# Two transformer layers: distance-biased conditioned attention, then masked attention, with MLPs

A Trainium2 kernel in raw Bass, and a series of changes to it. Each change is traced through the code, then its result is given.

The kernel runs N = 2 * B passes, one per layer and batch element; each engine has its own program, and counted semaphores order the engines. In a pass PE computes scores, DVE shifts them (with Pool in the first layer), PE transposes them, ACT takes exponentials into a ring, and `attend` or `attend_heads` multiplies them by `v_ext` in `pv_bank`. ACT copies that product out, PE transposes it back to tokens, and DVE divides by the sum in column HD and writes `attn`. Projections and MLP pieces rotate through `dense_bank` between the attention steps, guarded by `bank_free` and `piece_ready`. Passes of the second layer take either a per-head path over the last 128 keys or the general path, and both are built.

## The inputs

The reference program's inputs, by name, type and shape:

~~~text
x: float32 [8, 512, 256]
cond_1024: float32 [8, 256]
mask_BxS_bf1: bool [8, 512]
mask_BxS_bk0: bool [8, 512]
L0_cond_torus_dist: float32 [1, 512, 512]
L0_cond_ln1_g: float32 [256]
L0_cond_ln1_b: float32 [256]
L0_cond_Wqkv: float32 [256, 768]
L0_cond_Wout: float32 [256, 256]
L0_cond_torus_scale: float32 [16]
L0_cond_ln2_g: float32 [256]
L0_cond_ln2_b: float32 [256]
L0_cond_W1: float32 [256, 1024]
L0_cond_b1: float32 [1024]
L0_cond_W2: float32 [1024, 256]
L0_cond_b2: float32 [256]
L0_cond_Wt: float32 [256, 512]
L0_cond_bt: float32 [512]
L1_cond_qkv_w: float32 [256, 768]
L1_cond_proj_w: float32 [256, 256]
L1_cond_proj_b: float32 [256]
L1_cond_fc1_w: float32 [256, 1024]
L1_cond_fc1_b: float32 [1024]
L1_cond_fc2_w: float32 [1024, 256]
L1_cond_fc2_b: float32 [256]
L1_cond_ada1_w: float32 [256, 256]
L1_cond_ada1_b: float32 [256]
L1_cond_ada2_w: float32 [256, 1536]
L1_cond_ada2_b: float32 [1536]
~~~

## The kernel

This version passes the check below. Parts that the changes do not touch are left out, as marked.

~~~python
from contextlib import ExitStack
import concourse.bass as bass
from concourse import mybir
ALU = mybir.AluOpType
ACT = mybir.ActivationFunctionType
F32 = mybir.dt.float32
F32R = mybir.dt.float32r
U8 = mybir.dt.uint8
I32 = mybir.dt.int32
P = 128
EPS = 1e-5
PAD = 1e30
QUERY_SCALE = (-0.25, 0.25)
def build(nc, d, out):
    B, L, D = d["x"].shape
    H = d["L0_cond_torus_scale"].shape[0]
    F = d["L0_cond_W1"].shape[1]
    HD = D // H
    TT = L // P
    DC = D // P
    FCH = F // P
    HG = 4
    G = H // HG
    SLOT = P // HG
    KROWS = 4 * HD
    UNITS = 2 * H
    HALF = L // 2
    GQ = 2 * G
    TILES = 2 * UNITS
    RING = 6
    EARLY = L - P
    ROWS_LOADED = 9 * 16
    N = 2 * B
    DENSE = 3
    assert HD == 16 and TT == 4 and DC == 2 and G == 4 and FCH == 8
    FIRST = {0: [("v", 0)], 1: [("v", 1)], 2: [("t3", 0), ("t3", 1)], 4: [("v", 2)], 5: [("v", 3), ("t1", 0)],
             6: [("t1", 1)], 7: [("wout", 0)], 8: [("wout", 1)], 9: [("wout", 2)], 10: [("wout", 3)],
             11: [("qk", 0)], 12: [("qk", 1)], 13: [("qk", 2)], 14: [("qk", 3)], 15: [("t2", 0), ("t2", 1)],
             17: [("up", 0), ("up", 1), ("up", 2), ("up", 3)], 21: [("up", 4), ("up", 5), ("up", 6), ("up", 7)],
             27: [("down", 0)], 30: [("down", 1)], 32: [("down", 2)], 35: [("down", 3)]}
    STEPS = UNITS + 5
    FIRST_DOWN = {25: (0, 2), 26: (2, 5), 27: (5, 8), 28: (8, 12), 29: (12, 14), 30: (14, 17), 31: (17, 20),
                  32: (20, 24), 33: (24, 26), 34: (26, 29), 35: (29, 32)}
    FIRST_NORM = {2: ("stats", 0), 4: ("norm", 0), 11: ("stats", 1), 13: ("norm", 1)}
    ADD_BIAS = {14: 0, 15: 1, 16: 2, 17: 3}
    HEADS = {0: [("v", 3)], 1: [("t3", 0), ("t3", 1)],
# ... lines 47 to 50 left out
    HEAD_STEPS = H + 3
    HEADS_DOWN = {12: (0, 6), 13: (6, 12), 14: (12, 17), 15: (17, 21), 16: (21, 25), 17: (25, 28), 18: (28, 32)}
    HEADS_NORM = {0: ("norm", 1, range(2)), 1: ("norm", 1, range(2, TT)), 3: ("stats", 0),
                  5: ("norm", 0, range(2)), 6: ("norm", 0, range(2, TT))}
    ANY = {0: [("v", 0), ("v", 1)], 1: [("t3", 0), ("t3", 1)], 2: [("v", 2), ("v", 3)], 3: [("t1", 0), ("t1", 1)],
           4: [("wout", 0)], 5: [("wout", 1)], 6: [("wout", 2)], 7: [("wout", 3)], 9: [("qk", 0)],
           11: [("qk", 1)], 12: [("qk", 2)], 13: [("qk", 3)], 14: [("t2", 0), ("t2", 1)],
           17: [("up", 0), ("up", 1)], 19: [("up", 2), ("up", 3)], 21: [("up", 4), ("up", 5)],
           23: [("up", 6), ("up", 7)], 26: [("down", 0)], 28: [("down", 1)], 30: [("down", 2)], 32: [("down", 3)]}
    ANY_DOWN = {25 + n: (4 * n, 4 * n + 4) for n in range(FCH)}
    ANY_NORM = {2: ("norm", 1), 8: ("stats", 0), 10: ("norm", 0)}
    ATTEND = 7
    OUT = 8
    TOKENS = 9
    DIVIDE = 10
    TURN = 2
    FRONT = ("t1", "qk")
    BACK = ("t3", "wout", "t2", "up", "down")
    def bias_by_act(u):
        return u % 4 == 3
    def pass_of(piece, n):
        m = n - 1 if piece[0] in BACK else n + 1 if piece[0] in FRONT else n
        return m if 0 <= m < N else None
    def listed(table, n):
        return [(p, pass_of(p, n)) for k in sorted(table) for p in table[k] if pass_of(p, n) is not None]
    PLACE = []
    for second in (HEADS, ANY):
        order = listed(FIRST, -1)
# ... lines 79 to 83 left out
    def place(piece, n):
        return PLACE[chosen["any"]][piece, n]
    def pieces(table, k, n):
        return [(p, pass_of(p, n)) for p in table.get(k, []) if pass_of(p, n) is not None]
    with ExitStack() as ctx:
        def sb(name, shape, dt=F32):
            return ctx.enter_context(nc.sbuf_tensor(name, shape, dt))
        def ps(name):
            return ctx.enter_context(nc.psum_tensor(name, [P, L], F32))
        def sem(name):
            return ctx.enter_context(nc.semaphore(name))
        def dram(name, shape, dt=F32):
            return nc.dram_tensor(name, shape, dt, kind="Internal").ap()
        x_mid = dram("x_mid", (B, L, D))
        qk_halves = dram("qk_halves", (N, 2, 2, D, L))
        mod_rows = dram("mod_rows", (B, 4 * D))
        flags = dram("flags", (1, 1), I32)
        score = ctx.enter_context(nc.psum_tensor("score", [P, 2, L], F32))
        score_bank = [score[:, i, :] for i in range(2)]
        head_scores = score[:, :, :].rearrange("p a b -> p (a b)").rearrange("p (t k) -> p t k", t=TT)[:, :, HALF - P:HALF]
        turned_bank = [ps(f"turned{i}") for i in range(2)]
        pv_bank = ps("pv")
        token_bank = pv_bank[:, HALF:L]
        dense_bank = [ps(f"dense{i}") for i in range(DENSE)]
        w_qkv = sb("w_qkv", [P, 2, DC, 3 * D], F32R)
        w_out = sb("w_out", [P, 2, DC, D], F32R)
        w_up = sb("w_up", [P, 2, DC, F], F32R)
        w_down = sb("w_down", [P, FCH, D])
        up_bias = sb("up_bias", [P, FCH])
        down_bias = sb("down_bias", [P, D])
        out_bias = sb("out_bias", [P, D])
        ident = sb("ident", [P, P])
        minus_half = sb("minus_half", [P, TT])
        scale = sb("scale", [P, H])
        dist = sb("dist", [P, TT, L])
        ln1_gb = sb("ln1_gb", [P, 2, DC])
        ln2_gb = sb("ln2_gb", [P, 2, DC])
# ... lines 121 to 194 left out
        def bank_free(eng, piece, n):
            if place(piece, n) >= DENSE:
                eng.wait_ge(s[f"dense_used{place(piece, n) % DENSE}"], place(piece, n) // DENSE)
        def piece_read(eng, piece, n):
            eng.wait_ge(s[f"dense_used{place(piece, n) % DENSE}"], place(piece, n) // DENSE + 1)
        def piece_ready(eng, piece, n):
            eng.wait_ge(s["dense_ready"], place(piece, n) + 1)
# ... lines 202 to 225 left out
        def _(sp):
# ... lines 227 to 290 left out
            def prologue():
# ... lines 292 to 322 left out
                load_group(0, 1)
                sp.wait_ge(s["mod_ready"], 1)
                sp.dma_start(mod_rows, mod_out).then_inc(s["mod_stored"], 16)
                sp.wait_ge(s["flag_ready"], 1)
# ... lines 327 to 378 left out
            def epilogue():
                store_y(N - 2)
                load_res(N - 1)
                load_mod(N - 1)
                store_y(N - 1)
                sp.wait_ge(s["y_stored"], 16 * N)
            run(sp, prologue, turn, epilogue)
        @block.gpsimd
        def _(pool):
# ... lines 388 to 401 left out
            def subtract_max(n, u):
                for i in range(2):
                    t = 2 * u + i
                    pool.wait_ge(s["scores_used"], TILES * n + t + 1)
                    ins = pool.tensor_scalar(shifted[:, u % 3, i, :], shifted[:, u % 3, i, :], -1.0,
                                             row_max[:, t % 6:t % 6 + 1], ALU.mult, ALU.add)
                ins.then_inc(s["shifted_ready"], 1)
            def mask(m):
                pool.wait_ge(s["mask_loaded"], 16 * m + 16)
# ... lines 411 to 414 left out
            def value_mask(m):
                pool.wait_ge(s["probs_used"], GQ * m)
                pool.wait_ge(s["col_loaded"], 16 * (m - B) + 16)
                pool.tensor_copy(mask_colf[:, :], mask_col[:, :]).then_inc(s["col_ready"], 1)
# ... lines 419 to 434 left out
            def prologue():
                pool.memset(ident[:, :], 0.0).then_inc(s["pool_consts"], 1)
                pool.memset(minus_half[:, :], -0.5).then_inc(s["pool_consts"], 1)
                pool.wait_ge(s["pool_consts"], 1)
                pool.affine_select(out=ident[:, :], in_=ident[:, :], compare_op=ALU.not_equal, fill=1.0, base=0,
                                   pattern=[[-1, P]], channel_multiplier=1).then_inc(s["pool_consts"], 1)
                pool.wait_ge(s["pool_consts"], 3)
                pool.memset(q_rows[KROWS:KROWS + 1, :, :, :].bitcast(F32), 1.0).then_inc(s["ones_set"], 1)
                pool.wait_ge(s["ones_set"], 1)
                mask(0)
                inverse_std(0, 0)
                pool.wait_ge(s["dist_loaded"], 32)
                pool.wait_ge(s["down_loaded"], 48)
# ... lines 448 to 483 left out
            def epilogue():
                back(N - 1)
                inverse_std(N - 1, 1)
            run(pool, prologue, turn, epilogue)
        @block.tensor
        def _(pe):
# ... lines 490 to 500 left out
            def down_chunks(m, first, last):
                for i, c in (divmod(x, FCH) for x in range(first, last)):
                    piece = ("down", i)
                    if i == 0 and c == 0:
                        for last_up in range(DENSE):
                            piece_read(pe, ("up", FCH - 1 - last_up), m)
                        pe.wait_ge(s["down_loaded"], 48 if m < B else 96)
                    if c == 0:
                        bank_free(pe, piece, m)
                    mm = pe.matmul(bank_of(piece, m)[:, 0:D], hidden[:, c, P * i:P * i + P],
                                   w_down[:, c, :], start=(c == 0), stop=(c == FCH - 1))
                    if c == FCH - 1:
                        mm.then_inc(s["dense_ready"], 1)
            def dense(piece, m):
                name, i = piece
                if name == "down":
                    return
                bank = bank_of(piece, m)
                tokens = slice(P * i, P * i + P)
                every = slice(0, L)
                part = 1 + m // B
                if name == "t1":
                    if m < B:
                        pe.wait_ge(s["norm_ready0"], m + 1)
                    else:
                        pe.wait_ge(s["x_loaded"], 16 * m + 16)
                elif name == "qk" and i == 0:
                    pe.wait_ge(s["qkv_split"], 1 if m < B else 1 + DC)
                    halves_ready(pe, "t1", m)
                elif name == "t3":
                    pe.wait_ge(s["attn_ready"], GQ * m + GQ)
                elif name == "wout" and i == 0:
                    pe.wait_ge(s["out_split"], part)
                    halves_ready(pe, "t3", m)
                elif name == "t2":
                    if m < B:
                        pe.wait_ge(s["norm_ready1"], m + 1)
                    else:
                        pe.wait_ge(s["mid_ready"], m - B + 1)
                elif name == "up" and i == 0:
                    pe.wait_ge(s["up_split"], part)
                    halves_ready(pe, "t2", m)
                bank_free(pe, piece, m)
                if name == "t1":
                    mm = transposes(bank, x_norm if m < B else x_in_t, i)
                elif name == "qk":
                    col = D * (i % 2) + P * (i // 2)
                    mm = products(bank[:, :], [(halves(w_qkv, c, slice(col, col + P)), halves(feat_a, c, every))
                                               for c in range(DC)])
                elif name == "v":
                    mm = products(bank[:, 0:D], [(halves(feat_a, c, tokens), halves(w_qkv, c, slice(2 * D, 3 * D)))
                                                 for c in range(DC)])
                elif name == "t3":
                    mm = transposes(bank, attn, i)
                elif name == "wout":
                    mm = products(bank[:, 0:D], [(halves(feat_m, c, tokens), halves(w_out, c, slice(0, D)))
                                                 for c in range(DC)])
                elif name == "t2":
                    mm = transposes(bank, x_norm if m < B else x_res, i)
                else:
                    mm = products(bank[:, :], [(halves(w_up, c, tokens), halves(feat_m, c, every))
                                               for c in range(DC)])
                mm.then_inc(s["dense_ready"], 1)
# ... lines 564 to 576 left out
            def turn_unit(n, u):
                pe.wait_ge(s["shifted_ready"], UNITS * n + u + 1)
                for pair in range(2):
                    z = 2 * u + pair
                    if n > 0 or z > 1:
                        pe.wait_ge(s["probs_ready"], TILES * n + z - 1)
                    for kk in range(2):
                        kt = 2 * pair + kk
                        for i in range(2):
                            mm = pe.transpose(turned_bank[z % 2][:, HALF * kk + P * i:HALF * kk + P * i + P],
                                              shifted[:, u % 3, i, P * kt:P * kt + P], ident[:, :])
                    mm.then_inc(s["turned_ready"], 1)
            def attend(n, gq):
                if gq == 0:
                    for t in range(TT):
                        piece_read(pe, ("v", t), n)
                    if n >= B:
                        pe.wait_ge(s["vmask_ready"], n - B + 1)
                pe.wait_ge(s["probs_ready"], TILES * n + 8 * gq + 8)
                if n > 0 or gq > 0:
                    pe.wait_ge(s["attn_ready"], GQ * n + gq)
                for kt in range(TT):
                    for j in range(HG):
                        mm = pe.matmul(pv_bank[SLOT * j:SLOT * j + SLOT, 0:HALF],
                                       v_ext[:, kt, HG * (gq // 2) + j, :],
                                       probs[:, (4 * gq + j) % RING, kt, :], start=(kt == 0), stop=(kt == TT - 1),
                                       skip_group_check=True)
                mm.then_inc(s["probs_used"], 1)
            def to_tokens(n, gq):
                pe.wait_ge(s["head_out_ready"], GQ * n + gq + 1)
                for i in range(2):
                    mm = pe.transpose(token_bank[:, P * i:P * i + P], head_out[:, gq % 2, P * i:P * i + P],
                                      ident[:, :])
                mm.then_inc(s["token_ready"], 1)
            def head_scores_of(n, h):
                g, j = h // HG, h % HG
                if j == 0:
                    rows_loaded(n, g)
                pe.wait_ge(s["scores_used"], TILES * n + TT * h)
                for t in range(TT):
                    mm = pe.matmul(score[:, t // 2, HALF * (t % 2):HALF * (t % 2) + HALF],
                                   q_rows[:, g % 2, j, P * t:P * t + P], k_rows[:, g % 2, j, L - HALF:L],
                                   start=True, stop=True)
                mm.then_inc(s["scores_ready"], TT)
            def turn_head(n, h):
                pe.wait_ge(s["scores_used"], TILES * n + TT * h + TT)
                pe.wait_ge(s["probs_ready"], TILES * n + (TT * (h - 1) if n > B or h > 0 else 0))
                for t in range(TT):
                    mm = pe.transpose(turned_bank[h % 2][:, P * t:P * t + P],
                                      shifted[:, h % 3, 0, P * t:P * t + P], ident[:, :])
                mm.then_inc(s["turned_ready"], TT)
            def attend_heads(n, g):
                if g == 0:
                    piece_read(pe, ("v", TT - 1), n)
                    pe.wait_ge(s["vmask_ready"], n - B + 1)
                pe.wait_ge(s["probs_ready"], TILES * n + TT * HG * (g + 1))
                pe.wait_ge(s["attn_ready"], GQ * n + 2 * g)
                for j in range(HG):
                    mm = pe.matmul(pv_bank[SLOT * j:SLOT * j + SLOT, :], v_ext[:, TT - 1, HG * g + j, :],
                                   head_probs[:, (HG * g + j) % RING, :], start=True, stop=True,
                                   skip_group_check=True)
                mm.then_inc(s["probs_used"], 2)
            def heads_to_tokens(n, g):
                pe.wait_ge(s["head_out_ready"], GQ * n + 2 * g + 2)
                for t in range(TT):
                    mm = pe.transpose(pv_bank[:, P * t:P * t + P], all_out[:, P * t:P * t + P], ident[:, :])
                mm.then_inc(s["token_ready"], 2)
            def prologue():
                pe.wait_ge(s["cond_loaded"], 16 * 6)
                pe.wait_ge(s["cond_ready"], 1)
                for c in range(4):
                    for k in range(DC):
                        mm = pe.matmul(token_bank[:, B * c:B * c + B], w_t[:, k, P * c:P * c + P], cond_g[:, k, :],
                                       start=(k == 0), stop=(k == DC - 1))
                mm.then_inc(s["tp_ready"], 1)
                pe.wait_ge(s["pool_consts"], 3)
                for piece, m in listed(FIRST, -1):
                    dense(piece, m)
                pe.wait_ge(s["ada_loaded"], 16 * 4)
                for c in range(DC):
                    for k in range(DC):
                        mm = pe.matmul(pv_bank[:, B * c:B * c + B], ada1[:, k, P * c:P * c + P], cond_t[:, k, :],
                                       start=(k == 0), stop=(k == DC - 1))
                mm.then_inc(s["ada1_ready"], 1)
                pe.wait_ge(s["early_ready"], 1)
                pe.transpose(turned_bank[1][0:1, 0:B], early_max[:, :], ident[0:B, 0:B]).then_inc(s["early_turned"], 1)
                pe.wait_ge(s["silu_ready"], DC)
                for c in range(3):
                    for k in range(DC):
                        mm = pe.matmul((score_bank[0], score_bank[1], turned_bank[0])[c][0:B, :], u_t[:, k, :],
                                       ada2[:, k, L * c:L * c + L], start=(k == 0), stop=(k == DC - 1))
                    mm.then_inc(s["ada_ready"], 1)
                pe.wait_ge(s["ada_step"], 3)
                pe.wait_ge(s["flag_step"], 1)
                pe.wait_ge(s["value_ones"], 1)
                pe.wait_ge(s["ones_set"], 1)
            def turn(n):
                if n >= B and not chosen["any"]:
                    for k in range(HEAD_STEPS):
                        if k < H:
                            head_scores_of(n, k)
                        if 1 <= k <= H:
                            turn_head(n, k - 1)
                        if k >= 5 and (k - 5) % HG == 0:
                            attend_heads(n, (k - 5) // HG)
                        if k >= 6 and (k - 6) % HG == 0:
                            heads_to_tokens(n, (k - 6) // HG)
                        for piece, m in pieces(HEADS, k, n):
                            dense(piece, m)
                        if k in HEADS_DOWN:
                            down_chunks(n - 1, *HEADS_DOWN[k])
                    return
                table, down = (FIRST, FIRST_DOWN) if n < B else (ANY, ANY_DOWN)
                for k in range(STEPS):
                    if k < UNITS:
                        scores(n, k)
                    if k >= ATTEND and (k - ATTEND) % 4 == 0 and (k - ATTEND) // 4 < GQ:
                        attend(n, (k - ATTEND) // 4)
                    if TURN <= k < TURN + UNITS:
                        turn_unit(n, k - TURN)
                    if k >= TOKENS and (k - TOKENS) % 4 == 0:
                        to_tokens(n, (k - TOKENS) // 4)
                    for piece, m in pieces(table, k, n):
                        dense(piece, m)
                    if n > 0 and k in down:
                        down_chunks(n - 1, *down[k])
                for gq in range(GQ):
                    if TOKENS + 4 * gq >= STEPS:
                        to_tokens(n, gq)
            def epilogue():
                for piece, m in listed(ANY if chosen["any"] else HEADS, N):
                    dense(piece, m)
                down_chunks(N - 1, 0, TT * FCH)
            run(pe, prologue, turn, epilogue)
        @block.scalar
        def _(act):
            def take_high(wide, raw, loaded, high, part):
                act.wait_ge(s[loaded], 16 * part)
                act.activation(wide[:, 0, :, :], raw, ACT.Copy).then_inc(s[high], 1)
            def take_qkv_high(c):
                act.wait_ge(s["wqkv_loaded"], 48)
                act.activation(w_qkv[:, 0, c, :], raw_qkv_2[c], ACT.Copy).then_inc(s["qkv_high"], 1)
            def dense(piece, m):
                name, i = piece
                if name in ("wout", "down"):
                    return
                bank = bank_of(piece, m)
                piece_ready(act, piece, m)
                if name in ("t1", "t2", "t3"):
                    high = (feat_a if name == "t1" else feat_m)[:, 0, i, :]
                    if m < B and name != "t3":
                        if name == "t1":
                            if m == 0 and i == 0:
                                act.wait_ge(s["ab_ready"], 1)
                            factor, offset = (ab[:, x, i, m:m + 1] for x in range(2))
                        else:
                            factor, offset = (ln2_gb[:, x, i:i + 1] for x in range(2))
                        act.activation(feat_tmp[:, i, :], bank[:, :], ACT.Identity, scale=factor, bias=offset)\
                            .then_inc(used(piece, m), 1)
                        piece_read(act, piece, m)
                        act.activation(high, feat_tmp[:, i, :], ACT.Copy).then_inc(s[name + "_high"], 1)
                    else:
                        act.activation(high, bank[:, :], ACT.Copy).then_inc(s[name + "_high"], 1)
                elif name == "qk":
                    if i == 0:
                        if m > 0:
                            act.wait_ge(s["base_free"], m)
                    act.activation(qk_high[:, i, :], bank[:, :], ACT.Copy,
                                   scale=QUERY_SCALE[m // B] if i % 2 == 0 else 1.0).then_inc(s["qk_high"], 1)
                elif name == "v":
                    if m >= B:
                        act.wait_ge(s["col_ready"], m - B + 1)
                    if m > 0:
                        act.wait_ge(s["probs_used"], GQ * m)
                    act.activation(v_ext[:, i, :, 0:HD], bank[:, 0:D].rearrange("p (h e) -> p h e", h=H),
                                   ACT.Copy, scale=1.0 if m < B else mask_colf[:, i:i + 1])\
                        .then_inc(used(piece, m), 1)
                elif name == "up":
                    if i == 0:
                        act.wait_ge(s["down_loaded"], 48 if m < B else 96)
                    act.activation(hidden[:, i, :], bank[:, :], ACT.Gelu_apprx_tanh if m < B else ACT.Gelu,
                                   bias=up_bias[:, i:i + 1]).then_inc(used(piece, m), 1)
            def make_bias(n, u):
                h = HG * (u // 8) + u % 4
                half = u // 4 % 2
                if n > 0 or u > 1:
                    act.wait_ge(s["scores_used"], TILES * n + 2 * u - 2)
                act.activation(bias[:, u % 2, :, :], dist[:, 2 * half:2 * half + 2, :], ACT.Copy,
                               scale=scale[:, h:h + 1]).then_inc(s["act_bias_ready"], 1)
            def exps(n, u):
                if u == 0 and n > 0:
                    act.wait_ge(s["probs_used"], GQ * n)
                elif u >= RING and (u - RING) % HG == 0:
                    act.wait_ge(s["probs_used"], GQ * n + (u - RING) // HG + 1)
                for pair in range(2):
                    z = 2 * u + pair
                    act.wait_ge(s["turned_ready"], TILES * n + z + 1)
                    act.activation(probs[:, u % RING, 2 * pair:2 * pair + 2, :],
                                   turned_bank[z % 2][:, :].rearrange("p (a c) -> p a c", a=2), ACT.Exp)\
                        .then_inc(s["probs_ready"], 1)
            def take_out(n, gq):
                act.wait_ge(s["probs_used"], GQ * n + gq + 1)
                if n > 0 or gq > 1:
                    act.wait_ge(s["attn_ready"], GQ * n + gq - 1)
                act.activation(head_out[:, gq % 2, :], pv_bank[:, 0:HALF], ACT.Copy).then_inc(s["head_out_ready"], 1)
            def head_exp(n, h):
                if h == 0:
                    act.wait_ge(s["probs_used"], GQ * n)
                elif h >= RING and (h - RING) % HG == 0:
                    act.wait_ge(s["probs_used"], GQ * n + 2 * ((h - RING) // HG + 1))
                act.wait_ge(s["turned_ready"], TILES * n + TT * h + TT)
                act.activation(head_probs[:, h % RING, :], turned_bank[h % 2][:, :], ACT.Exp)\
                    .then_inc(s["probs_ready"], TT)
            def take_heads_out(n, g):
                act.wait_ge(s["probs_used"], GQ * n + 2 * g + 2)
                act.wait_ge(s["attn_ready"], GQ * n + 2 * g)
                act.activation(all_out, pv_bank[:, :], ACT.Copy).then_inc(s["head_out_ready"], 2)
            def prologue():
                act.wait_ge(s["cond_loaded"], 16 * 6)
# ... lines 796 to 801 left out
                for c in range(DC):
                    act.activation(u_t[:, c, :], pv_bank[:, B * c:B * c + B], ACT.Silu,
                                   bias=ada1_col[:, c:c + 1]).then_inc(s["silu_ready"], 1)
                take_high(w_out, raw_out[0], "wout_loaded", "out_high", 1)
                take_high(w_up, raw_up[0], "wup_loaded", "up_high", 1)
# ... lines 807 to 843 left out
            def epilogue():
                for piece, m in listed(ANY if chosen["any"] else HEADS, N):
                    dense(piece, m)
            run(act, prologue, turn, epilogue)
        @block.vector
        def _(dve):
            def take_low(wide, raw, high, split, part):
                dve.wait_ge(s[high], part)
                dve.tensor_tensor(wide[:, 1, :, :], raw, wide[:, 0, :, :].bitcast(F32), ALU.subtract)\
                    .then_inc(s[split], 1)
# ... lines 854 to 857 left out
            def norm_stats(m, i, src):
                for t in range(TT):
                    ins = dve.bn_stats(stats[:, i, t, :], src[:, t, :])
                ins.then_inc(s[f"stats_ready{i}"], 1)
                dve.wait_ge(s[f"stats_ready{i}"], m + 1)
                for t in range(TT):
                    ins = dve.bn_aggr(mean_var[:, i, t, :], stats[:, i, t, :])
                ins.then_inc(s[f"mean_ready{i}"], 1)
            def norm_apply(m, i, src):
                dve.wait_ge(s[f"rstd_ready{i}"], m + 1)
                for t in range(TT):
                    ins = dve.tensor_scalar(x_norm[:, t, :], src[:, t, :], mean_var[:, i, t, 0:1],
                                            rstd[:, i, t:t + 1], ALU.subtract, ALU.mult)
                ins.then_inc(s[f"norm_ready{i}"], 1)
            def modulate(m, i, tiles):
                out_t, done = ((x_res, "mid_ready"), (x_norm, "y_ready"))[i]
# ... lines 874 to 888 left out
                if tiles[-1] == TT - 1:
                    ins.then_inc(s[done], 1)
            def last_tiles_read(name, m):
                for t in range(DENSE):
                    piece_read(dve, (name, TT - 1 - t), m)
# ... lines 894 to 918 left out
            def dense(piece, m):
                name, i = piece
                bank = bank_of(piece, m)
                if name in ("t1", "t2", "t3"):
                    dve.wait_ge(s[name + "_high"], DC * m + i + 1)
                    feat = feat_a if name == "t1" else feat_m
                    if m < B and name != "t3":
                        dve.tensor_tensor(feat[:, 1, i, :], feat_tmp[:, i, :], feat[:, 0, i, :].bitcast(F32),
                                          ALU.subtract).then_inc(s[name + "_low"], 1)
                    else:
                        dve.tensor_tensor(feat[:, 1, i, :], bank[:, :], feat[:, 0, i, :].bitcast(F32),
                                          ALU.subtract).then_inc(used(piece, m), 1)
                elif name == "qk":
                    dve.wait_ge(s["qk_high"], 4 * m + i + 1)
                    dve.scalar_tensor_tensor(out=qk_low[:, i, :], in0=bank[:, :],
                                             scalar=QUERY_SCALE[m // B] if i % 2 == 0 else 1.0,
                                             in1=qk_high[:, i, :].bitcast(F32), op0=ALU.mult,
                                             op1=ALU.subtract).then_inc(used(piece, m), 1)
                elif name == "wout":
                    if i == 0 and m < B:
                        dve.wait_ge(s["res_loaded"], 16 * m + 16)
                    piece_ready(dve, piece, m)
                    dst, other = (x_res, x_res[:, i, :]) if m < B else (branch, out_bias[:, :])
                    dve.tensor_tensor(dst[:, i, :], other, bank[:, 0:D], ALU.add).then_inc(used(piece, m), 1)
                elif name == "down":
                    if m < B:
                        dve.wait_ge(s["bias_added"], TT * m + i + 1)
                    elif i == 0:
                        dve.wait_ge(s["down_loaded"], 96)
                    piece_ready(dve, piece, m)
                    dst, other = (x_norm, x_res[:, i, :]) if m < B else (branch, down_bias[:, :])
                    dve.tensor_tensor(dst[:, i, :], other, bank[:, 0:D], ALU.add).then_inc(used(piece, m), 1)
                    if i == TT - 1 and m < B:
                        last_tiles_read("down", m)
                        dve.sem_inc(s["y_ready"], 1)
            def shift_scores(n, u):
                for i in range(2):
                    t = 2 * u + i
                    if n < B and i == 0:
                        if bias_by_act(u):
                            dve.wait_ge(s["act_bias_ready"], 8 * n + u // 4 + 1)
                        else:
                            dve.wait_ge(s["bias_ready"], 24 * n + u + 1 - (u + 1) // 4)
                    dve.wait_ge(s["scores_ready"], TILES * n + t + 1)
                    if n < B:
                        dve.tensor_tensor_reduce(shifted[:, u % 3, i, :], score_bank[t % 2], bias[:, u % 2, i, :],
                                                 1.0, 3.0e38, ALU.add, ALU.min, row_max[:, t % 6:t % 6 + 1])\
                            .then_inc(s["scores_used"], 1)
                    else:
                        dve.tensor_tensor_reduce(shifted[:, u % 3, i, :], score_bank[t % 2], no_bias[:, :],
                                                 1.0, -3.0e38, ALU.add, ALU.max, row_max[:, t % 4:t % 4 + 1])\
                            .then_inc(s["scores_used"], 1)
                if n >= B:
                    for i in range(2):
                        t = 2 * u + i
                        dve.wait_ge(s["scores_used"], TILES * n + t + 1)
                        ins = dve.tensor_scalar(shifted[:, u % 3, i, :], shifted[:, u % 3, i, :],
                                                row_max[:, t % 4:t % 4 + 1], None, ALU.subtract)
                    ins.then_inc(s["shifted_ready"], 1)
            def divide(n, gq):
                dve.wait_ge(s["token_ready"], GQ * n + gq + 1)
                if gq == 0 and n > 0:
                    piece_ready(dve, ("t3", DC - 1), n - 1)
                heads = token_bank[:, 0:2 * P].rearrange("p (i j e) -> p i j e", i=2, e=SLOT)
                dve.reciprocal(inv_sum[:, 0:2, :], heads[:, :, :, HD]).then_inc(s["inv_ready"], 1)
                dve.wait_ge(s["inv_ready"], GQ * n + gq + 1)
                g, t0 = gq // 2, 2 * (gq % 2)
                for i in range(2):
                    ins = dve.tensor_tensor(attn[:, t0 + i, HG * HD * g:HG * HD * (g + 1)]
                                            .rearrange("p (j e) -> p j e", j=HG), heads[:, i, :, 0:HD],
                                            inv_sum[:, i, :].unsqueeze(2).broadcast_to([P, HG, HD]), ALU.mult)
                ins.then_inc(s["attn_ready"], 1)
            def shift_head(n, h):
                peak = row_max[:, TT * (h % 2):TT * (h % 2) + TT]
                dve.wait_ge(s["scores_ready"], TILES * n + TT * h + TT)
                dve.tensor_reduce(peak, head_scores, mybir.AxisListType.X, ALU.max).then_inc(s["peak_ready"], 1)
                dve.wait_ge(s["peak_ready"], H * (n - B) + h + 1)
                dve.tensor_tensor(shifted[:, h % 3, 0, :].rearrange("p (t k) -> p t k", t=TT), head_scores,
                                  peak.unsqueeze(2).broadcast_to([P, TT, P]), ALU.subtract)\
                    .then_inc(s["scores_used"], TT)
            def divide_heads(n, g):
                dve.wait_ge(s["token_ready"], GQ * n + 2 * g + 2)
                if g == 0:
                    piece_ready(dve, ("t3", DC - 1), n - 1)
                heads = pv_bank[:, :].rearrange("p (t j e) -> p t j e", t=TT, e=SLOT)
                dve.reciprocal(inv_sum[:, :, :], heads[:, :, :, HD]).then_inc(s["inv_ready"], 2)
                dve.wait_ge(s["inv_ready"], GQ * n + 2 * g + 2)
                dve.tensor_tensor(attn[:, :, HG * HD * g:HG * HD * (g + 1)].rearrange("p t (j e) -> p t j e", j=HG),
                                  heads[:, :, :, 0:HD],
                                  inv_sum[:, :, :].unsqueeze(3).broadcast_to([P, TT, HG, HD]), ALU.mult)\
                    .then_inc(s["attn_ready"], 2)
            def prologue():
                dve.memset(v_ext[:, :, :, :], 0.0).then_inc(s["value_ones"], 1)
                dve.wait_ge(s["value_ones"], 1)
# ... lines 1013 to 1015 left out
                dve.wait_ge(s["tp_ready"], 1)
                dve.tensor_tensor(tp[:, :, :], token_bank[:, 0:4 * B].rearrange("p (c b) -> p c b", c=4),
                                  bt_col[:, :].unsqueeze(2).broadcast_to([P, 4, B]), ALU.add).then_inc(s["ab_step"], 1)
                dve.wait_ge(s["ab_step"], 1)
                dve.tensor_scalar_add(tp[:, 0:2, :], tp[:, 0:2, :], 1.0).then_inc(s["ab_step"], 1)
                dve.wait_ge(s["ab_step"], 2)
                for x in range(2):
                    ins = dve.tensor_tensor(ab[:, x, :, :], tp[:, 0:2, :],
                                            ln1_gb[:, x, :].unsqueeze(2).broadcast_to([P, DC, B]), ALU.mult)
                ins.then_inc(s["ab_step"], 1)
                dve.wait_ge(s["ab_step"], 3)
                dve.tensor_tensor(ab[:, 1, :, :], ab[:, 1, :, :], tp[:, 2:4, :], ALU.add).then_inc(s["ab_ready"], 1)
# ... lines 1028 to 1045 left out
                for i in range(2):
                    shift, factor, gate = (ada[:, (3 * i + x) * D:(3 * i + x + 1) * D] for x in range(3))
                    dve.scalar_tensor_tensor(out=mod_out[:, 2 * i * D:(2 * i + 1) * D], in0=factor, scalar=1.0,
                                             in1=gate, op0=ALU.add, op1=ALU.mult)
                    ins = dve.tensor_tensor(mod_out[:, (2 * i + 1) * D:(2 * i + 2) * D], shift, gate, ALU.mult)
                ins.then_inc(s["mod_ready"], 1)
                take_low(w_out, raw_out[0], "out_high", "out_split", 1)
                take_low(w_up, raw_up[0], "up_high", "up_split", 1)
                dve.wait_ge(s["rest_loaded"], 48)
                dve.wait_ge(s["mod_ready"], 1)
            def turn(n):
                if n >= B and not chosen["any"]:
                    for k in range(HEAD_STEPS):
                        if k < H:
                            shift_head(n, k)
                        if k >= 6 and (k - 6) % HG == 0:
                            divide_heads(n, (k - 6) // HG)
                        for piece, m in pieces(HEADS, k, n):
                            dense(piece, m)
# ... lines 1065 to 1075 left out
                        take_low(w_up, raw_up[1], "up_high", "up_split", 2)
                    else:
                        second_norm("stats", 1, n - 1)
                    return
                if n == B:
                    dve.memset(no_bias[:, :], 0.0).then_inc(s["no_bias_set"], 1)
                    dve.wait_ge(s["no_bias_set"], 1)
                table = FIRST if n < B else ANY
                for k in range(STEPS):
                    if k >= DIVIDE and (k - DIVIDE) % 4 == 0:
                        divide(n, (k - DIVIDE) // 4)
                    if k < UNITS:
                        shift_scores(n, k)
                    for piece, m in pieces(table, k - 1, n):
                        dense(piece, m)
                    if n < B and k in FIRST_NORM:
                        what, i = FIRST_NORM[k]
                        m = n + 1 if i == 0 else n - 1
                        if 0 <= m < B:
                            first_norm(what, i, m)
                    if n >= B and k in ANY_NORM:
                        what, i = ANY_NORM[k]
                        if n - 1 - i >= B:
                            second_norm(what, i, n - 1 - i)
                        elif n == B and i == 0:
                            first_norm(what, 1, n - 1)
                    if n == B - 1 and k in (7, 8):
                        take_qkv_low(k - 7)
                    if n == B and k == 16:
                        take_low(w_out, raw_out[1], "out_high", "out_split", 2)
                for gq in range(GQ):
                    if DIVIDE + 4 * gq >= STEPS:
                        divide(n, gq)
                for piece, m in pieces(table, STEPS - 1, n):
                    dense(piece, m)
                if n == B:
                    take_low(w_up, raw_up[1], "up_high", "up_split", 2)
                elif n > B:
                    second_norm("stats", 1, n - 1)
            def epilogue():
                second_norm("norm", 1, N - 2)
                for piece, m in listed(ANY if chosen["any"] else HEADS, N):
                    dense(piece, m)
                    if piece == ("wout", TT - 1):
                        second_norm("stats", 0, m)
                        second_norm("norm", 0, m)
                second_norm("stats", 1, N - 1)
                second_norm("norm", 1, N - 1)
            run(dve, prologue, turn, epilogue)
_INS = ['x', 'cond_1024', 'mask_BxS_bf1', 'mask_BxS_bk0', 'L0_cond_torus_dist', 'L0_cond_ln1_g', 'L0_cond_ln1_b',
# ... lines 1126 to 1129 left out
def kernel(**inputs):
# ... lines 1131 to 1135 left out
    for name in _INS:
        a = np.ascontiguousarray(inputs[name])
        arrays[f"in_{name}"] = a
        d[name] = nc.dram_tensor(f"in_{name}", a.shape, mybir.dt.from_np(a.dtype), kind="ExternalInput").ap()
    out = nc.dram_tensor("out", inputs["x"].shape, F32, kind="ExternalOutput").ap()
# ... lines 1141 to 1144 left out
~~~

## The check

Each version is built for the chip and then run in the instruction-level simulator with its race detector on. The run must end, and the outputs must be finite and agree with the reference within bounds. A version can fail by a data race (a PSUM bank conflict among them), a semaphore race, a deadlock, NaN or inf, wrong values, a read of memory that it has not written, or a refusal by the build. The simulator fills memory that was never written with NaN and refuses most reads of bytes that still belong to an earlier tile.

## Change 1, to the kernel above

~~~diff
--- before.py
+++ after.py
@@ -31,7 +31,7 @@
     EARLY = L - P
     ROWS_LOADED = 9 * 16
     N = 2 * B
-    DENSE = 3
+    DENSE = 2
     assert HD == 16 and TT == 4 and DC == 2 and G == 4 and FCH == 8
     FIRST = {0: [("v", 0)], 1: [("v", 1)], 2: [("t3", 0), ("t3", 1)], 4: [("v", 2)], 5: [("v", 3), ("t1", 0)],
              6: [("t1", 1)], 7: [("wout", 0)], 8: [("wout", 1)], 9: [("wout", 2)], 10: [("wout", 3)],
@@ -61,8 +61,6 @@
     ANY_NORM = {2: ("norm", 1), 8: ("stats", 0), 10: ("norm", 0)}
     ATTEND = 7
     OUT = 8
-    TOKENS = 9
-    DIVIDE = 10
     TURN = 2
     FRONT = ("t1", "qk")
     BACK = ("t3", "wout", "t2", "up", "down")
@@ -103,7 +101,7 @@
         head_scores = score[:, :, :].rearrange("p a b -> p (a b)").rearrange("p (t k) -> p t k", t=TT)[:, :, HALF - P:HALF]
         turned_bank = [ps(f"turned{i}") for i in range(2)]
         pv_bank = ps("pv")
-        token_bank = pv_bank[:, HALF:L]
+        token_bank = ps("token")
         dense_bank = [ps(f"dense{i}") for i in range(DENSE)]
         w_qkv = sb("w_qkv", [P, 2, DC, 3 * D], F32R)
         w_out = sb("w_out", [P, 2, DC, D], F32R)
@@ -594,7 +592,7 @@
                         pe.wait_ge(s["vmask_ready"], n - B + 1)
                 pe.wait_ge(s["probs_ready"], TILES * n + 8 * gq + 8)
                 if n > 0 or gq > 0:
-                    pe.wait_ge(s["attn_ready"], GQ * n + gq)
+                    pe.wait_ge(s["head_out_ready"], GQ * n + gq)
                 for kt in range(TT):
                     for j in range(HG):
                         mm = pe.matmul(pv_bank[SLOT * j:SLOT * j + SLOT, 0:HALF],
@@ -604,6 +602,8 @@
                 mm.then_inc(s["probs_used"], 1)
             def to_tokens(n, gq):
                 pe.wait_ge(s["head_out_ready"], GQ * n + gq + 1)
+                if n > 0 or gq > 0:
+                    pe.wait_ge(s["attn_ready"], GQ * n + gq)
                 for i in range(2):
                     mm = pe.transpose(token_bank[:, P * i:P * i + P], head_out[:, gq % 2, P * i:P * i + P],
                                       ident[:, :])
@@ -630,7 +630,7 @@
                     piece_read(pe, ("v", TT - 1), n)
                     pe.wait_ge(s["vmask_ready"], n - B + 1)
                 pe.wait_ge(s["probs_ready"], TILES * n + TT * HG * (g + 1))
-                pe.wait_ge(s["attn_ready"], GQ * n + 2 * g)
+                pe.wait_ge(s["head_out_ready"], GQ * n + 2 * g)
                 for j in range(HG):
                     mm = pe.matmul(pv_bank[SLOT * j:SLOT * j + SLOT, :], v_ext[:, TT - 1, HG * g + j, :],
                                    head_probs[:, (HG * g + j) % RING, :], start=True, stop=True,
@@ -638,8 +638,9 @@
                 mm.then_inc(s["probs_used"], 2)
             def heads_to_tokens(n, g):
                 pe.wait_ge(s["head_out_ready"], GQ * n + 2 * g + 2)
+                pe.wait_ge(s["attn_ready"], GQ * n + 2 * g)
                 for t in range(TT):
-                    mm = pe.transpose(pv_bank[:, P * t:P * t + P], all_out[:, P * t:P * t + P], ident[:, :])
+                    mm = pe.transpose(token_bank[:, P * t:P * t + P], all_out[:, P * t:P * t + P], ident[:, :])
                 mm.then_inc(s["token_ready"], 2)
             def prologue():
                 pe.wait_ge(s["cond_loaded"], 16 * 6)
@@ -694,14 +695,14 @@
                         attend(n, (k - ATTEND) // 4)
                     if TURN <= k < TURN + UNITS:
                         turn_unit(n, k - TURN)
-                    if k >= TOKENS and (k - TOKENS) % 4 == 0:
-                        to_tokens(n, (k - TOKENS) // 4)
+                    if k >= OUT + 2 and (k - OUT - 2) % 4 == 0:
+                        to_tokens(n, (k - OUT - 2) // 4)
                     for piece, m in pieces(table, k, n):
                         dense(piece, m)
                     if n > 0 and k in down:
                         down_chunks(n - 1, *down[k])
                 for gq in range(GQ):
-                    if TOKENS + 4 * gq >= STEPS:
+                    if OUT + 2 + 4 * gq >= STEPS:
                         to_tokens(n, gq)
             def epilogue():
                 for piece, m in listed(ANY if chosen["any"] else HEADS, N):
@@ -1082,10 +1083,10 @@
                     dve.wait_ge(s["no_bias_set"], 1)
                 table = FIRST if n < B else ANY
                 for k in range(STEPS):
-                    if k >= DIVIDE and (k - DIVIDE) % 4 == 0:
-                        divide(n, (k - DIVIDE) // 4)
                     if k < UNITS:
                         shift_scores(n, k)
+                    if k >= OUT + 3 and (k - OUT - 3) % 4 == 0:
+                        divide(n, (k - OUT - 3) // 4)
                     for piece, m in pieces(table, k - 1, n):
                         dense(piece, m)
                     if n < B and k in FIRST_NORM:
@@ -1104,7 +1105,7 @@
                     if n == B and k == 16:
                         take_low(w_out, raw_out[1], "out_high", "out_split", 2)
                 for gq in range(GQ):
-                    if DIVIDE + 4 * gq >= STEPS:
+                    if OUT + 3 + 4 * gq >= STEPS:
                         divide(n, gq)
                 for piece, m in pieces(table, STEPS - 1, n):
                     dense(piece, m)
~~~

The change gives `token_bank` its own PSUM bank, cuts `DENSE` to 2, sends `heads_to_tokens` there, relaxes the `attend` and `attend_heads` waits to `head_out_ready`, and moves `to_tokens` and `divide` later. Two things are to be checked: whether `divide_heads` reads the bank that `heads_to_tokens` writes, and whether every reader of `pv_bank` has finished before `attend` or `attend_heads` overwrites it.

`heads_to_tokens` now transposes `all_out` into `token_bank[:, P * t:P * t + P]`. `divide_heads` is untouched and keeps `heads = pv_bank[:, :].rearrange(`. What lies there is the raw product of `attend_heads`: partition SLOT * j + e belongs to column e of `v_ext`, and the columns are queries. `dve.memset(v_ext[:, :, :, :], 0.0)` clears `v_ext`, values fill columns 0:HD, column HD carries the sum, and columns 17 to 31 are zero padding. Partitions whose index modulo 32 is 17 to 31 therefore hold zeros for every query.

`dve.reciprocal(inv_sum[:, :, :], heads[:, :, :, HD])` takes the reciprocal of those zeros, so 15 of every 32 partitions of `inv_sum` become inf in the first group of the per-head path.

The overwrites are ordered. `take_out` and `take_heads_out` raise `head_out_ready` after their copies. The late `divide_heads(n, g)` read precedes `shift_head(n, 4g + 7)`, or for g = 3 head 3 of the next pass, on the VectorE queue, a strict FIFO by the Trainium skill's page "PSUM — Partial Sum Buffer", and the next `attend_heads` waits through `probs_ready` for that head.

Verdict: it produces NaN or inf.

Result: the version produced NaN or inf.

~~~text
NonfiniteError: inv_sum has 15360 nonfinite elements, 46.875%
~~~

## Change 2, to the kernel above

~~~diff
--- before.py
+++ after.py
@@ -31,7 +31,7 @@
     EARLY = L - P
     ROWS_LOADED = 9 * 16
     N = 2 * B
-    DENSE = 3
+    DENSE = 2
     assert HD == 16 and TT == 4 and DC == 2 and G == 4 and FCH == 8
     FIRST = {0: [("v", 0)], 1: [("v", 1)], 2: [("t3", 0), ("t3", 1)], 4: [("v", 2)], 5: [("v", 3), ("t1", 0)],
              6: [("t1", 1)], 7: [("wout", 0)], 8: [("wout", 1)], 9: [("wout", 2)], 10: [("wout", 3)],
@@ -103,7 +103,7 @@
         head_scores = score[:, :, :].rearrange("p a b -> p (a b)").rearrange("p (t k) -> p t k", t=TT)[:, :, HALF - P:HALF]
         turned_bank = [ps(f"turned{i}") for i in range(2)]
         pv_bank = ps("pv")
-        token_bank = pv_bank[:, HALF:L]
+        token_bank = ps("token")
         dense_bank = [ps(f"dense{i}") for i in range(DENSE)]
         w_qkv = sb("w_qkv", [P, 2, DC, 3 * D], F32R)
         w_out = sb("w_out", [P, 2, DC, D], F32R)
@@ -594,7 +594,7 @@
                         pe.wait_ge(s["vmask_ready"], n - B + 1)
                 pe.wait_ge(s["probs_ready"], TILES * n + 8 * gq + 8)
                 if n > 0 or gq > 0:
-                    pe.wait_ge(s["attn_ready"], GQ * n + gq)
+                    pe.wait_ge(s["head_out_ready"], GQ * n + gq)
                 for kt in range(TT):
                     for j in range(HG):
                         mm = pe.matmul(pv_bank[SLOT * j:SLOT * j + SLOT, 0:HALF],
@@ -604,6 +604,8 @@
                 mm.then_inc(s["probs_used"], 1)
             def to_tokens(n, gq):
                 pe.wait_ge(s["head_out_ready"], GQ * n + gq + 1)
+                if n > 0 or gq > 0:
+                    pe.wait_ge(s["attn_ready"], GQ * n + gq)
                 for i in range(2):
                     mm = pe.transpose(token_bank[:, P * i:P * i + P], head_out[:, gq % 2, P * i:P * i + P],
                                       ident[:, :])
@@ -694,14 +696,14 @@
                         attend(n, (k - ATTEND) // 4)
                     if TURN <= k < TURN + UNITS:
                         turn_unit(n, k - TURN)
-                    if k >= TOKENS and (k - TOKENS) % 4 == 0:
-                        to_tokens(n, (k - TOKENS) // 4)
+                    if k >= OUT + 2 and (k - OUT - 2) % 4 == 0:
+                        to_tokens(n, (k - OUT - 2) // 4)
                     for piece, m in pieces(table, k, n):
                         dense(piece, m)
                     if n > 0 and k in down:
                         down_chunks(n - 1, *down[k])
                 for gq in range(GQ):
-                    if TOKENS + 4 * gq >= STEPS:
+                    if OUT + 2 + 4 * gq >= STEPS:
                         to_tokens(n, gq)
             def epilogue():
                 for piece, m in listed(ANY if chosen["any"] else HEADS, N):
@@ -1000,7 +1002,7 @@
                 dve.wait_ge(s["token_ready"], GQ * n + 2 * g + 2)
                 if g == 0:
                     piece_ready(dve, ("t3", DC - 1), n - 1)
-                heads = pv_bank[:, :].rearrange("p (t j e) -> p t j e", t=TT, e=SLOT)
+                heads = token_bank[:, :].rearrange("p (t j e) -> p t j e", t=TT, e=SLOT)
                 dve.reciprocal(inv_sum[:, :, :], heads[:, :, :, HD]).then_inc(s["inv_ready"], 2)
                 dve.wait_ge(s["inv_ready"], GQ * n + 2 * g + 2)
                 dve.tensor_tensor(attn[:, :, HG * HD * g:HG * HD * (g + 1)].rearrange("p t (j e) -> p t j e", j=HG),
@@ -1082,10 +1084,10 @@
                     dve.wait_ge(s["no_bias_set"], 1)
                 table = FIRST if n < B else ANY
                 for k in range(STEPS):
-                    if k >= DIVIDE and (k - DIVIDE) % 4 == 0:
-                        divide(n, (k - DIVIDE) // 4)
                     if k < UNITS:
                         shift_scores(n, k)
+                    if k >= OUT + 3 and (k - OUT - 3) % 4 == 0:
+                        divide(n, (k - OUT - 3) // 4)
                     for piece, m in pieces(table, k - 1, n):
                         dense(piece, m)
                     if n < B and k in FIRST_NORM:
@@ -1104,7 +1106,7 @@
                     if n == B and k == 16:
                         take_low(w_out, raw_out[1], "out_high", "out_split", 2)
                 for gq in range(GQ):
-                    if DIVIDE + 4 * gq >= STEPS:
+                    if OUT + 3 + 4 * gq >= STEPS:
                         divide(n, gq)
                 for piece, m in pieces(table, STEPS - 1, n):
                     dense(piece, m)
~~~

The change gives `token_bank` its own PSUM bank, cuts `DENSE` to 2, lets `attend` wait on `head_out_ready`, makes `divide_heads` read `token_bank`, and moves `to_tokens` and `divide` later. Two things are to be checked: whether `to_tokens` overwrites `token_bank` only after the previous `divide` has read it, and whether `heads_to_tokens` writes the bank that `divide_heads` reads.

`to_tokens(n, gq)` now waits for `attn_ready` at `GQ * n + gq`. `divide` adds 1 after its last read of `heads`, eight per pass, so that count is reached when `divide(n, gq - 1)` has finished. It runs in DVE step 7 + 4gq, while this `to_tokens` stands in PE step 10 + 4gq. The overwrite follows the read, and nothing closes a circle.

`heads_to_tokens` still writes `pe.transpose(pv_bank[:, P * t:P * t + P]`, and then raises `token_ready`. `divide_heads` waits for that count but now reads `token_bank[:, :]`, a separate bank. Its writers are the prologue, columns 0:4 * B inside the old 256-column view, and `to_tokens`, columns 0 to 255.

With t=TT and e=SLOT, the reciprocal reads columns 128t + 32j + 16. For t = 2 and 3 these start at 272, in a half that was never written. The first `divide_heads` therefore reads unwritten PSUM. Columns below 256 hold tokens of the preceding pass, a second fault that would only surface later as wrong values.

Verdict: it reads memory that it has not written, or goes out of bounds.

Result: the version read memory that it had not written, or went out of bounds.

~~~text
RuntimeError: Attempt to read data for psum tensor token (id: 5) accessed memory that's partially uninitialized
~~~

## Change 3, to the kernel above

This one passes the check and is taken as given; a later change starts from it.

~~~diff
--- before.py
+++ after.py
@@ -630,7 +630,7 @@
                     piece_read(pe, ("v", TT - 1), n)
                     pe.wait_ge(s["vmask_ready"], n - B + 1)
                 pe.wait_ge(s["probs_ready"], TILES * n + TT * HG * (g + 1))
-                pe.wait_ge(s["attn_ready"], GQ * n + 2 * g)
+                pe.wait_ge(s["head_out_ready"], GQ * n + 2 * g)
                 for j in range(HG):
                     mm = pe.matmul(pv_bank[SLOT * j:SLOT * j + SLOT, :], v_ext[:, TT - 1, HG * g + j, :],
                                    head_probs[:, (HG * g + j) % RING, :], start=True, stop=True,
@@ -701,7 +701,7 @@
                     if n > 0 and k in down:
                         down_chunks(n - 1, *down[k])
                 for gq in range(GQ):
-                    if TOKENS + 4 * gq >= STEPS:
+                    if OUT + 2 + 4 * gq >= STEPS:
                         to_tokens(n, gq)
             def epilogue():
                 for piece, m in listed(ANY if chosen["any"] else HEADS, N):
@@ -1082,10 +1082,10 @@
                     dve.wait_ge(s["no_bias_set"], 1)
                 table = FIRST if n < B else ANY
                 for k in range(STEPS):
-                    if k >= DIVIDE and (k - DIVIDE) % 4 == 0:
-                        divide(n, (k - DIVIDE) // 4)
                     if k < UNITS:
                         shift_scores(n, k)
+                    if k >= OUT + 3 and (k - OUT - 3) % 4 == 0:
+                        divide(n, (k - OUT - 3) // 4)
                     for piece, m in pieces(table, k - 1, n):
                         dense(piece, m)
                     if n < B and k in FIRST_NORM:
@@ -1104,7 +1104,7 @@
                     if n == B and k == 16:
                         take_low(w_out, raw_out[1], "out_high", "out_split", 2)
                 for gq in range(GQ):
-                    if DIVIDE + 4 * gq >= STEPS:
+                    if OUT + 3 + 4 * gq >= STEPS:
                         divide(n, gq)
                 for piece, m in pieces(table, STEPS - 1, n):
                     dense(piece, m)
~~~

## Change 4, on top of change 3

This one passes the check and is taken as given; later changes start from it.

~~~diff
--- before.py
+++ after.py
@@ -31,7 +31,7 @@
     EARLY = L - P
     ROWS_LOADED = 9 * 16
     N = 2 * B
-    DENSE = 3
+    DENSE = 2
     assert HD == 16 and TT == 4 and DC == 2 and G == 4 and FCH == 8
     FIRST = {0: [("v", 0)], 1: [("v", 1)], 2: [("t3", 0), ("t3", 1)], 4: [("v", 2)], 5: [("v", 3), ("t1", 0)],
              6: [("t1", 1)], 7: [("wout", 0)], 8: [("wout", 1)], 9: [("wout", 2)], 10: [("wout", 3)],
@@ -61,8 +61,6 @@
     ANY_NORM = {2: ("norm", 1), 8: ("stats", 0), 10: ("norm", 0)}
     ATTEND = 7
     OUT = 8
-    TOKENS = 9
-    DIVIDE = 10
     TURN = 2
     FRONT = ("t1", "qk")
     BACK = ("t3", "wout", "t2", "up", "down")
@@ -103,7 +101,7 @@
         head_scores = score[:, :, :].rearrange("p a b -> p (a b)").rearrange("p (t k) -> p t k", t=TT)[:, :, HALF - P:HALF]
         turned_bank = [ps(f"turned{i}") for i in range(2)]
         pv_bank = ps("pv")
-        token_bank = pv_bank[:, HALF:L]
+        token_bank = ps("token")
         dense_bank = [ps(f"dense{i}") for i in range(DENSE)]
         w_qkv = sb("w_qkv", [P, 2, DC, 3 * D], F32R)
         w_out = sb("w_out", [P, 2, DC, D], F32R)
@@ -594,7 +592,7 @@
                         pe.wait_ge(s["vmask_ready"], n - B + 1)
                 pe.wait_ge(s["probs_ready"], TILES * n + 8 * gq + 8)
                 if n > 0 or gq > 0:
-                    pe.wait_ge(s["attn_ready"], GQ * n + gq)
+                    pe.wait_ge(s["head_out_ready"], GQ * n + gq)
                 for kt in range(TT):
                     for j in range(HG):
                         mm = pe.matmul(pv_bank[SLOT * j:SLOT * j + SLOT, 0:HALF],
@@ -604,6 +602,8 @@
                 mm.then_inc(s["probs_used"], 1)
             def to_tokens(n, gq):
                 pe.wait_ge(s["head_out_ready"], GQ * n + gq + 1)
+                if n > 0 or gq > 0:
+                    pe.wait_ge(s["attn_ready"], GQ * n + gq)
                 for i in range(2):
                     mm = pe.transpose(token_bank[:, P * i:P * i + P], head_out[:, gq % 2, P * i:P * i + P],
                                       ident[:, :])
@@ -638,8 +638,9 @@
                 mm.then_inc(s["probs_used"], 2)
             def heads_to_tokens(n, g):
                 pe.wait_ge(s["head_out_ready"], GQ * n + 2 * g + 2)
+                pe.wait_ge(s["attn_ready"], GQ * n + 2 * g)
                 for t in range(TT):
-                    mm = pe.transpose(pv_bank[:, P * t:P * t + P], all_out[:, P * t:P * t + P], ident[:, :])
+                    mm = pe.transpose(token_bank[:, P * t:P * t + P], all_out[:, P * t:P * t + P], ident[:, :])
                 mm.then_inc(s["token_ready"], 2)
             def prologue():
                 pe.wait_ge(s["cond_loaded"], 16 * 6)
@@ -694,8 +695,8 @@
                         attend(n, (k - ATTEND) // 4)
                     if TURN <= k < TURN + UNITS:
                         turn_unit(n, k - TURN)
-                    if k >= TOKENS and (k - TOKENS) % 4 == 0:
-                        to_tokens(n, (k - TOKENS) // 4)
+                    if k >= OUT + 2 and (k - OUT - 2) % 4 == 0:
+                        to_tokens(n, (k - OUT - 2) // 4)
                     for piece, m in pieces(table, k, n):
                         dense(piece, m)
                     if n > 0 and k in down:
@@ -1000,7 +1001,7 @@
                 dve.wait_ge(s["token_ready"], GQ * n + 2 * g + 2)
                 if g == 0:
                     piece_ready(dve, ("t3", DC - 1), n - 1)
-                heads = pv_bank[:, :].rearrange("p (t j e) -> p t j e", t=TT, e=SLOT)
+                heads = token_bank[:, :].rearrange("p (t j e) -> p t j e", t=TT, e=SLOT)
                 dve.reciprocal(inv_sum[:, :, :], heads[:, :, :, HD]).then_inc(s["inv_ready"], 2)
                 dve.wait_ge(s["inv_ready"], GQ * n + 2 * g + 2)
                 dve.tensor_tensor(attn[:, :, HG * HD * g:HG * HD * (g + 1)].rearrange("p t (j e) -> p t j e", j=HG),
~~~

## Change 5, on top of change 4

~~~diff
--- before.py
+++ after.py
@@ -630,7 +630,7 @@
                     piece_read(pe, ("v", TT - 1), n)
                     pe.wait_ge(s["vmask_ready"], n - B + 1)
                 pe.wait_ge(s["probs_ready"], TILES * n + TT * HG * (g + 1))
-                pe.wait_ge(s["head_out_ready"], GQ * n + 2 * g)
+                pe.wait_ge(s["attn_ready"], GQ * n + 2 * g)
                 for j in range(HG):
                     mm = pe.matmul(pv_bank[SLOT * j:SLOT * j + SLOT, :], v_ext[:, TT - 1, HG * g + j, :],
                                    head_probs[:, (HG * g + j) % RING, :], start=True, stop=True,
~~~

The change makes `attend_heads` wait on `attn_ready` again instead of `head_out_ready`, with `token_bank` remaining a separate bank. Two things are to be checked: whether `divide_heads` can always raise `attn_ready` to `GQ * n + 2 * g` without needing that `attend_heads`, and whether the new wait still guarantees that `take_heads_out` has read `pv_bank` before it is overwritten.

`attend_heads(n, g)` stands in PE step 5 + 4g and waits for `attn_ready` at `GQ * n + 2 * g`. `divide_heads` adds 2 for each group, so the last increment needed is that of `divide_heads(n, g - 1)` in DVE step 2 + 4g. It waits for `token_ready` from `heads_to_tokens(n, g - 1)`, which PE issues in step 2 + 4g, three steps before this `attend_heads`. That transpose needs `head_out_ready` at GQ * n + 2g and `attn_ready` at GQ * n + 2(g - 1), both from group g - 1 or earlier. The `shift_head` ahead of the division uses scores that PE issues first in the same step. For g = 0 the count GQ * n is the total of the preceding passes. Nothing in the chain needs this `attend_heads`.

`take_heads_out(n, g - 1)` raises `head_out_ready` to GQ * n + 2g after copying `pv_bank`. `heads_to_tokens(n, g - 1)` waits for exactly that before it raises `token_ready`, and only then can `divide_heads` raise `attn_ready`. The new wait therefore includes the old one. For g = 0 the previous pass's last token transpose waited for `head_out_ready` at GQ * n in the same way.

Verdict: it passes the check.

Result: the version passed the check.
